# A change to a kernel

A Trainium2 kernel in raw Bass. Each change is traced through the code before it is run; then its result is given, and at the end why.

## The inputs

From the reference program:

~~~python
kernel_name = 'mk_gnn_ffn_d4_gnn_r32_4947c1'
~~~

The reference program's inputs, by name, type and shape:

~~~text
x: float32 [3125, 256]
src: int32 [50000]
dst: int32 [50000]
edge_weight: float32 [50000]
node_vec: float32 [3125]
L0_gnn_W: float32 [256, 256]
L0_ffn_gate_w: float32 [256, 8]
L0_ffn_gate_b: float32 [8]
L0_ffn_w1: float32 [8, 256, 1024]
L0_ffn_b1: float32 [8, 1024]
L0_ffn_w2: float32 [8, 1024, 256]
L0_ffn_b2: float32 [8, 256]
L1_gnn_W: float32 [3, 256, 256]
L1_gnn_b: float32 [3, 256]
L1_ffn_Wr: float32 [256, 8]
L1_ffn_W1s: float32 [256, 1024]
L1_ffn_b1s: float32 [1024]
L1_ffn_W2s: float32 [1024, 256]
L1_ffn_b2s: float32 [256]
L1_ffn_W1p: float32 [8, 256, 1024]
L1_ffn_b1p: float32 [8, 1024]
L1_ffn_W2p: float32 [8, 1024, 256]
L1_ffn_b2p: float32 [8, 256]
L2_gnn_W: float32 [256, 256]
L2_gnn_b: float32 [256]
L2_gnn_gamma: float32 [256]
L2_gnn_beta: float32 [256]
L2_ffn_router_w1: float32 [256, 128]
L2_ffn_router_b1: float32 [128]
L2_ffn_router_w2: float32 [128, 6]
L2_ffn_router_b2: float32 [6]
L2_ffn_expert_w1: float32 [6, 256, 256]
L2_ffn_expert_b1: float32 [6, 256]
L2_ffn_expert_w2: float32 [6, 256, 256]
L2_ffn_expert_b2: float32 [6, 256]
L2_ffn_expert_w3: float32 [6, 256, 256]
L2_ffn_expert_b3: float32 [6, 256]
L3_gnn_gat_w: float32 [256, 256]
L3_gnn_gat_a_src: float32 [4, 64]
L3_gnn_gat_a_tgt: float32 [4, 64]
L3_gnn_gat_b: float32 [256]
L3_gnn_ln_local_g: float32 [256]
L3_gnn_ln_local_b: float32 [256]
L3_gnn_ln_global_g: float32 [256]
L3_gnn_ln_global_b: float32 [256]
L3_gnn_ln2_g: float32 [256]
L3_gnn_ln2_b: float32 [256]
L3_gnn_in_proj_w: float32 [512, 256]
L3_gnn_conv_w: float32 [256, 4]
L3_gnn_conv_b: float32 [256]
L3_gnn_x_proj_w: float32 [48, 256]
L3_gnn_dt_proj_w: float32 [256, 16]
L3_gnn_dt_proj_b: float32 [256]
L3_gnn_A_log: float32 [256, 16]
L3_gnn_D_param: float32 [256]
L3_gnn_out_proj_w: float32 [256, 256]
L3_gnn_wl: float32 [256, 256]
L3_gnn_wg: float32 [256, 256]
L3_gnn_ff1_w: float32 [512, 256]
L3_gnn_ff1_b: float32 [512]
L3_gnn_ff2_w: float32 [256, 512]
L3_gnn_ff2_b: float32 [256]
L3_ffn_W1: float32 [256, 1024]
L3_ffn_b1: float32 [1024]
L3_ffn_Wg: float32 [1024, 8]
L3_ffn_bg: float32 [8]
L3_ffn_Wd: float32 [8, 1024, 256]
L3_ffn_bd: float32 [8, 256]
~~~

## The kernel

This version passes the check below. Parts that the changes do not touch are left out, as marked.

~~~python
from contextlib import ExitStack
import concourse.bass as bass
from concourse import mybir
ALU = mybir.AluOpType
ACT = mybir.ActivationFunctionType
F32 = mybir.dt.float32
# ... lines 7 to 12 stand in the diff
N_NODES = 3125
D = 256
KD = D // P
NT = (N_NODES + P - 1) // P
NP = NT * P
LAST = N_NODES - (NT - 1) * P
G = 5
NG = NT // G
N_EDGES = 50000
EP, EC = 125, 400
SLOT_TILES = (N_EDGES + NT * (P - 1)) // P
RING = 16
HALF = RING // 2
ST = (SLOT_TILES + RING - 1) // RING * RING
SP_ = ST + RING
# ... lines 28 to 31 left out
HEADS, STATES, TAPS, RANK = 4, 16, 4, 16
CH = 400
NCH = NP // CH
TC = 640
NTC = NP // TC
STEP = RING // 2
STEPS = ST // STEP
ROW = D + HEADS
DEAD = NP - 1
PARTS = 3
ds, ts = bass.ds, bass.ts
SEMAPHORES = {"hardware": range(124, 150), "engine": range(150, 250)}
ROW_DMAS = range(100, 100 + RING + 2)
class Phase:
# ... lines 46 to 50 left out
    def sem(self, name, kind="engine"):
        s = self.ctx.enter_context(self.nc.semaphore(f"{self.name}_{name}", next(self.free[kind])))
        self.nums.append(s.num)
        return s
    def sems(self, name, n, kind="engine"):
        return [self.sem(f"{name}{i}", kind) for i in range(n)]
    def row_dmas(self, n, each):
        return [RowDma(self.nc, j, each) for j in range(n)]
    def sb(self, name, shape, dt=F32):
        return self.ctx.enter_context(self.nc.sbuf_tensor(f"{self.name}_{name}", shape, dt))
    def ps(self, name, shape, dt=F32):
        return self.ctx.enter_context(self.nc.psum_tensor(f"{self.name}_{name}", shape, dt))
# ... lines 63 to 71 left out
        self.sem = nc.row_dma[j]
# ... lines 73 to 76 left out
class Chain:
    def __init__(self, eng, sem):
        self.eng, self.sem, self.n = eng, sem, 0
    def __call__(self, ins):
        self.n += 1
        ins.then_inc(self.sem, 1)
        self.eng.wait_ge(self.sem, self.n)
GROUP = 10
# ... lines 85 to 87 left out
COLUMNS = 4
SCATTERED = 240
def load_constants(nc, k, edges):
    with Phase(nc, "init") as ph:
# ... lines 92 to 94 left out
        with nc.Block() as b:
            @b.sync
            def _(sp):
                for (buf, source), s in zip(edges, ld):
                    sp.dma_start(buf[:, :], source).then_inc(s, 16)
                for s in ld:
                    sp.wait_ge(s, 16)
# ... lines 102 to 117 left out
            def _(g):
# ... lines 119 to 121 left out
                g.affine_select(out=k.ident[:, :], in_=k.ident[:, :], compare_op=ALU.not_equal, fill=1.0,
                                base=0, pattern=[[-1, P]], channel_multiplier=1).then_inc(gp, 1)
                g.affine_select(out=k.before[:, :], in_=k.before[:, :], compare_op=ALU.is_ge, fill=1.0,
                                base=0, pattern=[[-1, P]], channel_multiplier=1).then_inc(gp, 1)
# ... lines 126 to 139 left out
        self.k, self.lists = k, lists
        self.cleared, self.hot, self.away, self.stood, self.drawn, self.listed, self.chain, self.passed = (
            ph.sem("ss_" + n) for n in ("cleared", "hot", "away", "stood", "drawn", "listed", "chain", "passed"))
        self.zero = ph.sb("ss_zero", [EP, ST], BF16)
        self.lanes, self.tiles = ph.sb("ss_lanes", [EP, 2, HALF, P]), ph.sb("ss_tiles", [EP, 2, HALF, ST])
        self.row, self.none, self.lane = (ph.sb("ss_" + n, [P, ST]) for n in ("row", "none", "lane"))
        self.row_i, self.part = ph.sb("ss_row_i", [P, ST], I32), ph.sb("ss_part", [P, ST], I32)
        self.sums = ph.ps("ss_sums", [P, 512])
# ... lines 148 to 174 left out
        mm = pe.matmul(self.sums[:, 0:ST], self.lanes[:, b, j, :], self.tiles[:, b, j, :], start=False, stop=False)
# ... lines 176 to 181 left out
        gi, kl, _, _ = self.lists
# ... lines 183 to 188 left out
def sort_edges(nc, k, x, keys, wt, ns, by_src, by_dst, rec, vrow_dram, table, eps=1e-5):
    with Phase(nc, "es") as ph:
        xld, filled, back, vst = ph.sems("xld", 2, "hardware"), ph.sem("filled", "hardware"), ph.sem("back", "hardware"), ph.sem("vst", "hardware")
        stored = ph.sems("stored", G, "hardware")
        columns = [sum(c // HALF % 2 == h for c in range(SCATTERED)) for h in range(2)]
        placed, passed = [RowDma(nc, RING + h, 16 * columns[h]) for h in range(2)], ph.sem("passed")
        prepared, copied, dve, slots, split_keys = (ph.sem(n) for n in ("prepared", "copied", "dve", "slots", "split"))
        hot, ranked, counts, offsets, weighed, summed, marked, owned = (ph.sems(n, 2) for n in ("hot", "ranked", "counts", "offsets", "weighed", "summed", "marked", "owned"))
        oh_ready, used, hi_ready, lo_ready, away, drawn, moved_on = (ph.sem(n) for n in ("oh", "used", "hi", "lo", "away", "drawn", "onward"))
        valued, vturned, measured, rooted, root, rowed = (ph.sem(n) for n in ("valued", "vturned", "stats", "rooted", "root", "rowed"))
        C = EC - SCATTERED
# ... lines 200 to 203 left out
        got, none, lane_of, got_i, part = (work[:, 2 * n * ST:2 * (n + 1) * ST].bitcast(t) for n, t in enumerate((F32, F32, F32, I32, I32)))
        lane, tile, slot, tile_f = (ph.sb(n, [EP, EC]) for n in ("lane", "tile", "slot", "tile_f"))
        cnt, offb, nt_i, nt, endt, start = ph.sb("cnt", [EP, NT]), ph.sb("offb", [P, NT]), ph.sb("nt_i", [P, NT], I32), ph.sb("nt", [P, NT]), ph.sb("endt", [P, NT]), ph.sb("start", [P, NT])
        diag, first, begun = ph.sb("diag", [NT, NT]), ph.sb("first", [NT, 1]), ph.sb("begun", [NT, SP_])
# ... lines 208 to 211 left out
        ohl, ohw = (spare[:, COLUMNS * n:COLUMNS * (n + P)].rearrange("p (c n) -> p c n", n=P) for n in (ST, ST + P))
# ... lines 213 to 224 left out
        with nc.Block() as b:
# ... lines 226 to 263 left out
            def _(v):
# ... lines 265 to 299 left out
                def place(q, lane, tile):
                    v.wait_ge(summed[q], 1)
# ... lines 302 to 309 left out
                def high_hots(n):
                    cols = slice(n * CHUNK % EC, n * CHUNK % EC + CHUNK)
                    if n >= HIGH:
                        v.wait_ge(drawn, LOW + (n - HIGH + 1) * CHUNK // GROUP)
                    v.tensor_tensor(ohhi[:, ts(n % HIGH, CHUNK), :], k.iota[0:EP, 0:NT].unsqueeze(1).broadcast_to([EP, CHUNK, NT]),
                                    spread(hi[:, n * CHUNK // EC, cols], NT), ALU.is_equal).then_inc(hi_ready, 1)
                def column(i):
                    at, col = i % COLUMNS, SCATTERED + i
                    if i >= COLUMNS:
                        v.wait_ge(used, i - COLUMNS + 1)
                    v.tensor_scalar(oht[:, at, :], k.iota[0:EP, 0:ST], tile[:, col:col + 1], None, ALU.is_equal)
                    v.tensor_scalar(ohl[:, at, :], k.iota[0:EP, 0:P], lane[:, col:col + 1], val_s[:, i:i + 1], ALU.is_equal, ALU.mult)
                    v.tensor_scalar(ohw[:, at, :], k.iota[0:EP, 0:P], lane[:, col:col + 1], wt[:, col:col + 1], ALU.is_equal, ALU.mult).then_inc(oh_ready, 1)
# ... lines 323 to 332 left out
                place(0, lane[:, :], tile[:, :])
                c(v.scalar_tensor_tensor(slot[:, :], lane[:, :], float(ST), tile[:, :], ALU.mult, ALU.add))
                c(v.tensor_copy(tgt[:, :], slot[:, :]))
                v.sem_inc(slots, 1)
                tail = slice(SCATTERED, EC)
                c(v.tensor_copy(val_s[:, :], keys[1][:, tail]))
                c(v.scalar_tensor_tensor(val_s[:, :], val_s[:, :], float(P), lo[:, 0, tail], ALU.mult, ALU.add))
                c(v.tensor_scalar(val_s[:, :], val_s[:, :], 1.0, None, ALU.add))
# ... lines 341 to 346 stand in the diff
                v.wait_ge(xld[0], 16)
                gi, kl, wl, _ = by_src
                for i in range(2, C):
                    column(i)
# ... lines 351 to 354 left out
                    elif i == NT + 2:
# ... lines 356 to 358 left out
                        c(v.tensor_tensor(dif[:, :], st[:, :, 1], st[:, :, 4], ALU.subtract))
# ... lines 360 to 364 left out
                    elif RANK0 <= i <= RANK0 + NT:
                        rank_step(1, i - RANK0)
                    elif i == RANK0 + NT + 1:
                        count(1)
                    elif i == RANK0 + NT + 4:
# ... lines 370 to 392 left out
                    elif NORM0 < i <= NORM0 + NT:
                        t = i - NORM0 - 1
                        if t >= G:
                            v.wait_ge(stored[t % G], 16 * (t // G))
                        v.tensor_scalar(stage[:, t % G, :], k.x[:, t, :], mean[:, t:t + 1], rstd[:, t:t + 1], ALU.subtract, ALU.mult).then_inc(rowed, 1)
# ... lines 398 to 452 left out
            def _(pe):
# ... lines 454 to 465 left out
                def degrees(n):
# ... lines 467 to 469 left out
                    for j in range(GROUP):
                        col = n * GROUP + j
                        mm = pe.matmul(pdeg[:, q, 0:NT], ohlo[:, n % LOW, j, :], ohhi[:, col % (HIGH * CHUNK), :], start=col % EC == 0, stop=col % EC == EC - 1)
                    mm.then_inc(drawn, 1)
                def column(i):
# ... lines 475 to 529 left out
        tdone, evac, stored = ph.sems("tdone", G), ph.sems("evac", G), ph.sems("stored", G, "hardware")
# ... lines 531 to 569 left out
            def _(a):
                a.wait_ge(dve, NT + 7)
                a.activation(rstd[:, :], var[:, :], ACT.Sqrt).then_inc(root, 1)
                if dest is not None:
                    with a.Fori(0, NG) as i:
                        for j in range(G):
                            a.wait_ge(tdone[j], i + 1)
                            a.copy(dest[:, :, ds((i * G + j) * P, P)], pt[:, j, 0:D].rearrange("p (k n) -> p k n", k=KD)).then_inc(evac[j], 1)
# ... lines 578 to 589 left out
                def _(sp):
                    sp.dma_start(spill, k.x).then_inc(spilled, 16)
                    sp.wait_ge(spilled, 16)
            if table is not None:
                @b.sync
                def _(sp):
                    with sp.Fori(0, NG) as i:
                        for j in range(G):
                            sp.wait_ge(ready, i * G + j + 1)
                            sp.dma_start(table[ds((i * G + j) * P, P), 0:D], stage[:, j, :]).then_inc(stored[j], 16)
                    for s in stored:
                        sp.wait_ge(s, 16 * NG)
# ... lines 602 to 604 left out
def aggregate(nc, name, k, lists, table, acc, clear, second=None):
    gi, kl, wl, own = lists
    iters = ST // RING
    with Phase(nc, name) as ph:
        staged, landed, passed = ph.sem("staged"), ph.row_dmas(RING, 16 * iters), ph.sem("passed")
        oh_ready, summed, added = ph.sem("oh"), ph.sem("summed"), ph.sem("added")
        ix = ph.sb("ix", [P, RING], U32)
        rows, oh = ph.sb("rows", [P, RING, D]), ph.sb("oh", [P, RING, P])
        NB = 4
        pa = ph.ps("pa", [P, NB, 512])
        sort = SecondSort(ph, k, second) if second is not None else None
        split = SecondSort.HALVES // 2 if sort else 0
        with nc.Block() as b:
            @b.gpsimd
            def _(g):
                with g.Fori(0, iters) as i:
                    for j in range(RING):
                        if j % HALF == 0:
                            g.wait_ge(staged, 2 * i + j // HALF + 1)
                            g.sem_inc(passed, 1)
                        g.indirect_dma_start(rows[:, j, :], None, table,
                                             bass.IndirectOffsetOnAxis(ap=ix[:, j:j + 1], axis=0)).then_inc(landed[j].sem, 16)
            def one_hots(v, first, h):
                for j in range(h * HALF, (h + 1) * HALF):
                    col = first + j
# ... lines 630 to 636 left out
            def _(v):
                number = [v.alloc_register(f"{name}_tile{j}") for j in range(HALF)]
# ... lines 639 to 648 left out
                def sweep(i, sorting):
                    for h in range(2):
# ... lines 651 to 654 left out
                        for j in range(h * HALF, (h + 1) * HALF):
                            tile = tiles[j % HALF]
                            v.wait_ge(summed, i * RING + j + 1)
                            v.wait_ge(added, i * RING + j + NB)
                            v.tensor_tensor(acc[:, :, ts(tile, P)], acc[:, :, ts(tile, P)],
                                            pa[:, j % NB, 0:D].rearrange("p (k n) -> p k n", k=KD), ALU.add).then_inc(added, 1)
                        v.tensor_copy(ix[:, h * HALF:(h + 1) * HALF], gi[:, ds(i * RING + RING + h * HALF, HALF)]).then_inc(staged, 1)
# ... lines 662 to 672 left out
                def _(a):
                    sort.tile_hots(a)
            @b.tensor
            def _(pe):
                def sweep(i, sorting):
                    for j in range(RING):
                        landed[j].wait(pe, 16 * i + 16)
                        pe.wait_ge(oh_ready, i * RING + j + 1)
                        pe.wait_ge(added, i * RING + j + 1)
                        for q in range(KD):
                            mm = pe.matmul(pa[:, j % NB, q * P:(q + 1) * P], rows[:, j, q * P:(q + 1) * P], oh[:, j, :],
                                           start=True, stop=True)
                        mm.then_inc(summed, 1)
                        if sorting:
                            sort.column(pe, 2 * i + j // HALF, j // HALF, j % HALF)
                if split:
                    sort.begin(pe)
                    with pe.Fori(0, split) as i:
                        sweep(i, True)
                    sort.end(pe)
                    for i in range(split, iters):
                        sweep(i, False)
# ... lines 695 to 700 stand in the diff
        free, ready = ph.sems("free", G), ph.sem("ready")
        tdone, evac, stored = ph.sems("tdone", G), ph.sem("evac"), ph.sems("stored", G, "hardware")
        wsb = ph.sb("w", [P, KD, D])
        ast = ph.sb("ast", [P, G, KD, P])
        tmp, out = ph.sb("tmp", [P, G, D]), ph.sb("out", [P, G, D])
        bb = ph.sb("bb", [P, D])
        pz = ph.ps("pz", [P, G, 512])
        def slot(j):
# ... lines 709 to 711 left out
        with nc.Block() as b:
            @b.sync
            def _(sp):
# ... lines 715 to 717 left out
                if mode in ("next", "rows"):
                    with sp.Fori(0, NG) as i:
                        for j in range(G):
                            sp.wait_ge(ready, i * G + j + 1)
                            sp.dma_start(table[ds((i * G + j) * P, P), :], out[:, j, :]).then_inc(stored[j], 16)
                    for s in stored:
                        sp.wait_ge(s, 16 * NG)
            @b.scalar
            def _(a):
                with a.Fori(0, NG) as i:
                    for j in range(G):
                        a.wait_ge(mul[j], i)
                        a.copy(ast[:, j, :, :], acc[:, :, ds((i * G + j) * P, P)]).then_inc(inn[j], 1)
                    if mode == "next":
                        for j in range(G):
                            a.wait_ge(tdone[j], i + 1)
                            a.sem_inc(passed, 1)
                            a.copy(acc[:, :, ds((i * G + j) * P, P)], slot(j).rearrange("p (k n) -> p k n", k=KD)).then_inc(evac, 1)
# ... lines 736 to 794 left out
def logits(nc, name, k, hidden, w, bias, E, lg, act=None, w_in=None, b_in=None):
    C = NP // NG
    H = C // 2
    FT = hidden // P
    MB = min(4, 2 * FT)
    with Phase(nc, name) as ph:
        ld = ph.sem("ld", "hardware")
        mid, mid_act = ph.sem("mid"), ph.sem("mid_act")
        passed = ph.sem("passed")
# ... lines 804 to 807 left out
        if w_in is not None:
            win, bin_ = ph.sb("win", [P, KD, hidden]), ph.sb("bin", [P, FT])
            hs = ph.sb("hs", [P, 2, FT, H])
            pm = ph.ps("pm", [P, 4, 512])
# ... lines 812 to 814 left out
            def _(sp):
                sp.dma_start(wsb[:, :, :], w.rearrange("(f p) e -> p f e", p=P)).then_inc(ld, 16)
                if bias is not None:
                    sp.dma_start(bsb[:, :], bias.rearrange("(e a) -> e a", a=1)).then_inc(ld, 16)
                if w_in is not None:
                    sp.dma_start(win[:, :, :], w_in.rearrange("(k p) f -> p k f", p=P)).then_inc(ld, 16)
                    sp.dma_start(bin_[:, :], b_in).then_inc(ld, 16)
# ... lines 822 to 863 left out
            def _(v):
                with v.Fori(0, NG) as i:
                    v.wait_ge(tr, i + 1)
                    v.tensor_copy(lg[:, ds(i * G, G), :], pt[:, 0:G * E].rearrange("p (t e) -> p t e", e=E)).then_inc(put, 1)
# ... lines 868 to 881 left out
class SharedExpert:
    HALF = G * P // 2
# ... lines 884 to 889 left out
        self.ph, self.py = ph.ps("sh_ph", [P, 2, 512]), ph.ps("sh_py", [P, 2, 512])
        self.ld, self.raised, self.bent, self.given, self.added, self.biased = (
            ph.sem("sh_ld", "hardware"), ph.sem("sh_raised"), ph.sem("sh_bent"), ph.sem("sh_given"), ph.sem("sh_added"), ph.sem("sh_biased"))
    def load(self, sp):
        w1, b1, w2, b2 = self.weights
        sp.dma_start(self.w1[:, :, :], w1.rearrange("(k p) f -> p k f", p=P)).then_inc(self.ld, 16)
        sp.dma_start(self.b1[:, :], b1).then_inc(self.ld, 16)
        sp.dma_start(self.w2[:, :, :], w2.rearrange("(f p) n -> p f n", p=P)).then_inc(self.ld, 16)
        sp.dma_start(self.b2[:, :], b2.partition_broadcast(P)).then_inc(self.ld, 16)
# ... lines 899 to 934 left out
    def add(self, v):
        x = self.k.x
        for t in range(NT):
            v.wait_ge(self.given, t + 1)
            v.wait_ge(self.biased, t + 1)
            v.tensor_tensor(x[:, t, :], x[:, t, :], self.py[:, t % 2, 0:D], ALU.add).then_inc(self.added, 1)
def route(nc, name, k, lg, E, kind, nblocks, share=None, size=BLOCK, values=None):
    C = {"capacity": 1, "top1": 1, "shared": 2, "soft2": 2}[kind]
    EE = E
    N = C * NT
    SB = (EE * CAP_ROWS if kind == "capacity" else nblocks * size) // P
    with Phase(nc, name) as ph:
        dve, a_in, a_out, cnt, off = ph.sem("dve"), ph.sem("a_in"), ph.sem("a_out"), ph.sem("cnt"), ph.sem("off")
        hot, drawn, spread_out = ph.sem("hot"), ph.sem("drawn"), ph.sem("spread_out", "hardware")
# ... lines 949 to 951 left out
        before, tot, incl = (ph.sb(n, [P, N, EE]) for n in ("before", "tot", "incl"))
        nb_i, nb, endb, startb = ph.sb("nb_i", [P, EE], I32), ph.sb("nb", [P, EE]), ph.sb("endb", [P, EE]), ph.sb("startb", [P, EE])
        pos, base, kept, tgt = ph.sb("pos", [P, N]), ph.sb("base", [P, N]), ph.sb("kept", [P, N]), ph.sb("tgt", [P, N])
        slot_i, part, tile = ph.sb("slot_i", [P, N], I32), ph.sb("part", [P, N], I32), ph.sb("tile", [P, N])
        lane16, iota16, same = ph.sb("lane16", [P, N], BF16), ph.sb("iota16", [P, P], BF16), ph.sb("same", [P, N, SB], BF16)
        tiles, lanes = ph.sb("tiles", [P, N, 2, SB], BF16), ph.sb("lanes", [P, N, P], BF16)
        first, total = ph.sb("first", [P, NT]), ph.sb("total", [P, SB])
# ... lines 959 to 1056 left out
            def _(a):
                a.wait_ge(a_in, 1)
                a.activation(lg[:, :, :], lg[:, :, :], ACT.Exp).then_inc(a_out, 1)
                if kind == "soft2":
                    a.wait_ge(a_in, 2)
                    a.activation(k.coef[:, NT:2 * NT], k.coef[:, NT:2 * NT], ACT.Exp).then_inc(a_out, 1)
                if share is not None:
                    sh.bend(a)
# ... lines 1065 to 1092 left out
                def _(sp):
                    sp.dma_start(k.t[:, 0, :], values.partition_broadcast(P)).then_inc(spread_out, 16)
                    sp.wait_ge(spread_out, 16)
            if share is not None:
                @b.sync
                def _(sp):
                    sh.load(sp)
                @b.gpsimd
                def _(g):
                    sh.bias(g)
def expert_blocks(nc, name, k, table, ybuf, nblocks, hidden, last, size=BLOCK, rank=False):
# ... lines 1104 to 1106 left out
    NB, NR = 4, size // P
# ... lines 1108 to 1114 left out
    with Phase(nc, name) as ph:
        first = ph.sems("first", 2, "hardware")
# ... lines 1117 to 1119 left out
        stored, passed = ph.row_dmas(2, 16 * (nblocks // 2)), ph.sem("passed")
        xb, xt = ph.sb("xb", [P, 2, NR, D]), ph.sb("xt", [P, 2, KD, size])
        ws, bs = [], []
        for q, (w, _, _) in enumerate(hidden):
# ... lines 1124 to 1129 left out
        pt, phid, py = ph.ps("pt", [P, 2, 512]), ph.ps("phid", [P, NB, 512]), ph.ps("py", [P, 2, 512])
        ranks = NodeRanks(ph, k) if rank else None
        iters = nblocks // 2
        with nc.Block() as b:
            @b.sync
            def _(sp):
# ... lines 1136 to 1138 left out
                with sp.Fori(0, iters) as i:
                    for s in range(2):
                        B = i * 2 + s
# ... lines 1142 to 1151 left out
            def _(pe):
# ... lines 1153 to 1162 left out
                def block(i, s, more):
                    B = i * 2 + s
# ... lines 1165 to 1199 left out
            def _(a):
# ... lines 1201 to 1206 left out
                def block(i, s, more):
                    B = i * 2 + s
# ... lines 1209 to 1268 left out
    def __init__(self, acc, w, bias=None):
        self.acc, self.w, self.bias = acc, w, bias
    def begin(self, nc, k, ph):
        self.k = k
        self.ld, self.mul, self.added = ph.sem("ld", "hardware"), ph.sem("mul"), ph.sem("added")
# ... lines 1274 to 1277 left out
    def load(self, sp):
        sp.dma_start(self.wsb[:, :, :], self.w.rearrange("(k p) n -> p k n", p=P)).then_inc(self.ld, 16)
        if self.bias is not None:
            sp.dma_start(self.bb[:, :], self.bias.partition_broadcast(P)).then_inc(self.ld, 16)
# ... lines 1282 to 1308 left out
    RING = 16
# ... lines 1310 to 1314 left out
        self.once, self.added, self.passed = ph.sem("once"), ph.sem("added"), ph.sem("passed")
        self.rows = ph.sb("rows", [P, self.RING, self.choices, D])
# ... lines 1317 to 1337 left out
    TB, SLOTS = 3, 2 * G
# ... lines 1339 to 1347 left out
            stored = ph.sems("stored", SLOTS, "hardware")
# ... lines 1349 to 1359 left out
        groups = [range(sum(sizes[:g]), sum(sizes[:g + 1])) for g in range(len(sizes))]
# ... lines 1361 to 1386 left out
                def _(g):
                    source.fetch(g)
# ... lines 1389 to 1482 left out
        groups = [range(sum(sizes[:g]), sum(sizes[:g + 1])) for g in range(len(sizes))]
# ... lines 1484 to 1486 left out
            def _(g):
                source.fetch(g)
            @b.vector
            def _(v):
                for tiles in groups:
                    source.update(v, tiles)
            @b.sync
            def _(sp):
                for n, tiles in enumerate(groups):
                    first, end = tiles[0], min(tiles[-1] + 1, NT - 1)
                    sp.wait_ge(source.added, tiles[-1] + 1)
                    sp.dma_start(out[first * P:end * P, :].rearrange("(t p) d -> p t d", p=P), k.x[:, first:end, :]).then_inc(done[n], 16)
                sp.dma_start(out[(NT - 1) * P:N_NODES, :], k.x[0:LAST, NT - 1, :]).then_inc(done[-1], 16)
                for d in done:
                    sp.wait_ge(d, 16)
def batch_norm(nc, k, gamma, beta, eps=1e-5):
    with Phase(nc, "bn") as ph:
        ld, dve, summed, centred, squared, root = ph.sem("ld", "hardware"), ph.sem("dve"), ph.sem("summed"), ph.sem("centred"), ph.sem("squared"), ph.sem("root")
        gm, bt, mean, var = (ph.sb(n, [P, D]) for n in ("gm", "bt", "mean", "var"))
        sq = ph.sb("sq", [P, G, D])
        tmp, zero, cleared = ph.sb("tmp", [P, G, D]), ph.sb("zero", [P, D]), ph.sem("cleared")
        pm = ph.ps("pm", [P, 2, 512])
        with nc.Block() as b:
            @b.sync
            def _(sp):
                sp.dma_start(gm[:, :], gamma.partition_broadcast(P)).then_inc(ld, 16)
                sp.dma_start(bt[:, :], beta.partition_broadcast(P)).then_inc(ld, 16)
# ... lines 1514 to 1571 left out
def affine_norm(nc, name, k, src, gain, bias, dest, add, eps=1e-5, refill=None):
# ... lines 1573 to 1580 left out
            def _(sp):
                sp.dma_start(gb[:, :], gain.partition_broadcast(P)).then_inc(ld, 16)
                sp.dma_start(bb[:, :], bias.partition_broadcast(P)).then_inc(ld, 16)
                if refill is not None:
                    sp.dma_start(k.x, refill).then_inc(filled, 16)
                    sp.wait_ge(filled, 16)
# ... lines 1587 to 1623 left out
            def _(a):
                a.wait_ge(dve, NT + 7)
                a.activation(rstd[:, :], var[:, :], ACT.Sqrt).then_inc(root, 1)
def turn(nc, name, k, dest, rows=None, table=None):
# ... lines 1628 to 1635 left out
                def _(sp):
                    with sp.Fori(0, NG) as i:
                        for j in range(G):
                            sp.wait_ge(tdone[j], i)
                            sp.dma_start(stage[:, j, :], table[ds((i * G + j) * P, P), :]).then_inc(landed[j], 16)
            else:
                @b.vector
                def _(v):
                    with v.Fori(0, NG) as i:
                        for j in range(G):
                            v.wait_ge(tdone[j], i)
                            v.tensor_copy(stage[:, j, :], rows[:, ds(i * G + j, 1), :].rearrange("p a d -> p (a d)")).then_inc(staged, 1)
# ... lines 1648 to 1660 left out
            def _(a):
                with a.Fori(0, NG) as i:
                    for j in range(G):
                        a.wait_ge(tdone[j], i + 1)
                        a.copy(dest[:, :, ds((i * G + j) * P, P)], pt[:, j, 0:D].rearrange("p (k n) -> p k n", k=KD)).then_inc(evac[j], 1)
# ... lines 1666 to 1672 left out
            def _(a):
                with a.Fori(0, NG) as i:
                    for j in range(G):
                        a.wait_ge(tdone[j], i)
                        a.copy(stage[:, j, :, :], src[:, :, ds((i * G + j) * P, P)]).then_inc(staged, 1)
            @b.tensor
            def _(pe):
                with pe.Fori(0, NG) as i:
                    for j in range(G):
                        pe.wait_ge(staged, i * G + j + 1)
                        pe.wait_ge(evac[j], i)
                        for q in range(KD):
                            mm = pe.transpose(pt[:, j, q * P:(q + 1) * P], stage[:, j, q, :], k.ident[:, :])
                        mm.then_inc(tdone[j], 1)
            @b.vector
            def _(v):
                with v.Fori(0, NG) as i:
                    for j in range(G):
                        v.wait_ge(tdone[j], i + 1)
                        v.tensor_copy(rows[:, ds(i * G + j, 1), :].rearrange("p a d -> p (a d)"), pt[:, j, 0:D]).then_inc(evac[j], 1)
# ... lines 1693 to 1699 left out
            def _(a):
                with a.Fori(0, NCH // 2) as i:
                    for s in range(2):
                        a.wait_ge(landed[s], 16 * i + 16)
                        a.activation(z[:, s, :, :], z[:, s, :, :], ACT.Silu).then_inc(silu, 1)
# ... lines 1705 to 1715 left out
            def _(v):
                v.sem_inc(used, 2)
                with v.Fori(0, NCH // 2) as i:
                    for s in range(2):
                        v.wait_ge(silu, 2 * i + s + 1)
                        t = k.t[:, :, ds((2 * i + s) * CH, CH)]
                        v.tensor_tensor(t, t, z[:, s, :, :], ALU.mult).then_inc(used, 1)
# ... lines 1723 to 1725 left out
        staged, passed, added = ph.sem("staged"), ph.sem("passed"), ph.sem("added")
        ix, rows = ph.sb("ix", [P, G], U32), ph.sb("rows", [P, G, D])
        with nc.Block() as b:
            @b.gpsimd
            def _(g):
                with g.Fori(0, NG) as i:
                    for j in range(G):
                        g.wait_ge(staged, i * G + j + 1)
                        g.sem_inc(passed, 1)
                        g.indirect_dma_start(rows[:, j, :], None, table, bass.IndirectOffsetOnAxis(ap=ix[:, j:j + 1], axis=0)).then_inc(landed[j].sem, 16)
# ... lines 1736 to 1750 left out
        begun, risen, powered, told = ph.sem("begun"), ph.sem("risen"), ph.sem("powered"), ph.sem("told")
        first, tall, tops, gap = ph.sb("first", [1, STEPS]), ph.sb("tall", [1, NT, STEPS]), ph.sb("tops", [1, NT]), ph.sb("gap", [1, NT])
# ... lines 1753 to 1755 left out
            def _(sp):
                sp.dma_start(bb[:, :], bias.partition_broadcast(P)).then_inc(ld, 16)
# ... lines 1758 to 1787 left out
            def _(pe):
                pe.wait_ge(risen, 1)
                pe.matmul(pb[:, 0:NT], k.ones[0:1, :], gap[:, :], start=True, stop=True).then_inc(told, 1)
            @b.scalar
            def _(a):
                a.wait_ge(begun, 7)
                a.activation(gap[:, :], gap[:, :], ACT.Exp).then_inc(powered, 1)
                a.wait_ge(dve, 5 + HEADS)
                a.activation(low[:, :, :], low[:, :, :], ACT.Exp).then_inc(act, 1)
# ... lines 1797 to 1808 left out
            def _(sp):
                for dst, w in ((wls, wl), (wgs, wg), (w1s, w1), (w2s, w2)):
                    sp.dma_start(dst[:, :, :], w.rearrange("(k p) n -> p k n", p=P)).then_inc(ld, 16)
                sp.dma_start(b1s[:, :], b1).then_inc(ld, 16)
                sp.dma_start(b2s[:, :], b2).then_inc(ld, 16)
# ... lines 1814 to 1892 left out
        self.k, self.table, self.kl_rows, self.ag = k, table, kl_rows, ag
        self.gi, self.kl, _, self.own = lists
        self.landed = ph.row_dmas(2, 16 * STEP * (STEPS // 2))
        self.near = ph.sems("at_near", 2, "hardware")
        self.picked, self.hot, self.turned_hot, self.looked, self.joined, self.topped = (ph.sem("at_" + n) for n in ("picked", "hot", "turned_hot", "looked", "joined", "topped"))
        self.turned, self.risen, self.told, self.held, self.powered, self.fallen = (ph.sem("at_" + n) for n in ("turned", "risen", "told", "held", "powered", "fallen"))
        self.weighed, self.summed, self.added, self.chain, self.passed, self.asked, self.went = (ph.sem("at_" + n) for n in ("weighed", "summed", "added", "chain", "passed", "asked", "went"))
        self.ix = ph.sb("at_ix", [P, 2, STEP], U32)
        self.rows, self.oh = ph.sb("at_rows", [P, RING, ROW]), ph.sb("at_oh", [P, RING, P])
# ... lines 1902 to 1905 left out
        self.pa, self.gl, self.pm = ph.ps("at_pa", [P, 2, 512]), ph.ps("at_gl", [P, 2, 256]), ph.ps("at_pm", [P, 512])
# ... lines 1907 to 2060 left out
            def _(g):
                for t in range(NT):
                    g.indirect_dma_start(xs, bass.IndirectOffsetOnAxis(ap=k.rank[:, t:t + 1], axis=0), k.y[:, t, :], None).then_inc(placed.sem, 16)
                placed.wait(g, 16 * NT)
# ... lines 2065 to 2105 left out
def mamba_and_attention(nc, k, w, lists, kl_rows, drams):
# ... lines 2107 to 2111 left out
    HN = NP // 2
    with Phase(nc, "mx") as ph:
# ... lines 2114 to 2140 left out
        with nc.Block() as b:
# ... lines 2142 to 2196 left out
            def _(g):
                ga.gather(g)
# ... lines 2199 to 2410 left out
            def _(v):
# ... lines 2412 to 2480 left out
                for half in range(2):
                    before = preceding(C0 + 2, half)
# ... lines 2483 to 2534 left out
                with v.Fori(0, NTC) as t:
                    with v.Fori(0, STATES // 4) as n:
                        for p in range(2):
                            d = t * (STATES // 4) + n
                            pair = (t * (STATES // 4) + n) * 2 + p
                            before = preceding(d + N0, p)
# ... lines 2541 to 2557 left out
                end = (STEPS // 2 - 1, 1)
                ga.add(v, *end, ga.tiles(v, *end))
def attention_layer(nc, k, a, by_dst, source, drams):
    xs, ys, zs, bc, table, kl_rows, x_kept, y_kept = drams
# ... lines 2562 to 2564 left out
        def sb(name, shape, dt=F32):
            return ctx.enter_context(nc.sbuf_tensor(name, shape, dt))
# ... lines 2567 to 2584 left out
class Keep:
    pass
def program(nc, a, out):
    k = Keep()
    with ExitStack() as ctx:
        def sb(name, shape, dt=F32):
            return ctx.enter_context(nc.sbuf_tensor(name, shape, dt))
        def dram(name, shape, dt=F32):
            return nc.dram_tensor(name, shape, dt).ap()
        x_sb, y_sb, k.t = sb("x_sb", [P, KD * (NP + TAPS - 1)]), sb("y_sb", [P, NT * ROW]), sb("t_sb", [P, KD, NP])
# ... lines 2595 to 2598 left out
        k.ident, k.before, k.ones, k.onesmask = (sb(n, [P, P]) for n in ("ident", "before", "ones", "onesmask"))
        k.iota, k.onerow = sb("iota", [P, SP_]), sb("onerow", [P, EC])
        k.pnum, k.pnum_i, k.lastmask = sb("pnum", [P, 1]), sb("pnum_i", [P, 1], I32), sb("lastmask", [P, 1])
        k.dinv, k.deg_in, k.deg_out = sb("dinv", [P, NT]), sb("deg_in", [P, NT]), sb("deg_out", [P, NT])
        by_src = (sb("s_gi", [P, SP_], U32), sb("s_kl", [P, SP_]), sb("s_wl", [P, SP_]), sb("s_own", [1, SP_], I32))
        by_dst = (sb("d_gi", [P, SP_], U32), sb("d_kl", [P, SP_]), None, sb("d_own", [1, SP_], I32))
        k.lg, k.expert, k.small = sb("lg", [P, NT, 8]), sb("expert", [P, NT, 9]), sb("small", [P, NT])
# ... lines 2606 to 2611 stand in the diff
        nc.row_dma = [ctx.enter_context(nc.semaphore(f"row_dma{j}", n)) for j, n in enumerate(ROW_DMAS)]
        table = dram("table", (NP, D))
# ... lines 2614 to 2619 stand in the diff
        with nc.sbuf_tensor("src", [EP, EC], I32) as src, nc.sbuf_tensor("dst", [EP, EC], I32) as dst, nc.sbuf_tensor("wt", [EP, EC], F32) as wt, nc.sbuf_tensor("ns", [P, NT], F32) as ns:
# ... lines 2621 to 2632 stand in the diff
        nb = block_count(2 * N_NODES, 8)
# ... lines 2634 to 2640 stand in the diff
        logits(nc, "g5", k, P, a["L2_ffn_router_w2"], a["L2_ffn_router_b2"], 6, k.lg[:, :, 0:6], ACT.Relu, a["L2_ffn_router_w1"], a["L2_ffn_router_b1"])
        nb = block_count(2 * N_NODES, 6)
        route(nc, "r5", k, k.lg[:, :, 0:6], 6, "soft2", nb)
        expert_blocks(nc, "e5", k, table, ybuf, nb, [(a["L2_ffn_expert_w1"], a["L2_ffn_expert_b1"], ACT.Relu), (a["L2_ffn_expert_w2"], a["L2_ffn_expert_b2"], ACT.Relu)],
                      (a["L2_ffn_expert_w3"], a["L2_ffn_expert_b3"]))
        last = Gathered(ybuf[0:nb * BLOCK, :], 2)
        attention_layer(nc, k, a, by_dst, last, (xs, ys, zs, bc, heads, kl_rows, x_kept, y_kept))
# ... lines 2648 to 2691 left out
~~~

## The check

Each version is built for the chip and then run in the instruction-level simulator with its race detector on. The run must end, and the outputs must be finite and agree with the reference within bounds. A version can fail by a data race, a semaphore race, a deadlock, NaN or inf, wrong values, a read of memory that it has not written, or a refusal by the build. The simulator fills memory that was never written with NaN and refuses most reads of bytes that still belong to an earlier tile.

## Change 1, to the kernel above

~~~diff
--- before.py
+++ after.py
@@ -7,6 +7,8 @@
 BF16 = mybir.dt.bfloat16
 I32 = mybir.dt.int32
 U32 = mybir.dt.uint32
+U16 = mybir.dt.uint16
+F16 = mybir.dt.float16
 AX_X = mybir.AxisListType.X
 RMAX = bass.bass_isa.ReduceOp.max
 P = 128
@@ -341,6 +343,8 @@
                 column(0)
                 column(1)
                 owners(0, by_src)
+                c(v.tensor_copy(k.span[:, 0:1], first[:, :]))
+                c(v.scalar_tensor_tensor(diag[:, :], nt[0:NT, :], 1.0, k.ident[0:NT, 0:NT], ALU.mult, ALU.mult, accum_out=k.span[:, 1:2]))
                 split(1)
                 v.wait_ge(weighed[0], NT)
                 v.wait_ge(xld[1], 16)
@@ -695,6 +699,220 @@
                 else:
                     with pe.Fori(0, iters) as i:
                         sweep(i, False)
+class Tally:
+    ROWS = 4
+    GROUPS = (N_EDGES + NT * P * ROWS) // (P * ROWS)
+    WIDE = 4 * P
+    BANKS = (NP + WIDE - 1) // WIDE
+    BLANK = ST
+    RING = 4
+    @classmethod
+    def width(cls, a):
+        return min(cls.WIDE, NP - a * cls.WIDE)
+def tally_edges(nc, k, lists, counts):
+    gi, kl, _, _ = lists
+    ROWS, GROUPS, WIDE, BANKS, R = Tally.ROWS, Tally.GROUPS, Tally.WIDE, Tally.BANKS, Tally.RING
+    SLOTS, LEFT = GROUPS * ROWS, BANKS * P
+    with Phase(nc, "ty") as ph:
+        chain, drawn, cleared, hot, summed, taken, passed, numbered, stepped = (ph.sem(n) for n in ("chain", "drawn", "cleared", "hot", "summed", "taken", "passed", "numbered", "stepped"))
+        stored = ph.sems("stored", R, "hardware")
+        number, near = ph.sb("number", [P, LEFT], I32), ph.sb("near", [P, LEFT], F16)
+        part = ph.sb("part", [P, SP_], I32)
+        right, left, none = (ph.sb(n, [P, SP_]) for n in ("right", "left", "none"))
+        place, begun, slot = (ph.sb(n, [NT, SLOTS]) for n in ("place", "begun", "slot"))
+        groups_i, groups, first, end, shift, final = (ph.sb(n, [NT, 1], I32 if n == "groups_i" else F32) for n in ("groups_i", "groups", "first", "end", "shift", "final"))
+        column = ph.sb("column", [1, SLOTS], I32)
+        ohr, ohl = ph.sb("ohr", [P, 2, ROWS, WIDE], BF16), ph.sb("ohl", [P, 2, ROWS, LEFT], BF16)
+        new, snap = ph.sb("new", [P, 2, NP], U16), ph.sb("snap", [P, R, NP], U16)
+        pc, pm = ph.ps("pc", [P, BANKS, 512]), ph.ps("pm", [P, 512])
+        begin, rows = k.span[:, 0:1], k.span[:, 1:2]
+        rounds, BEHIND = GROUPS // R, 2
+        with nc.Block() as b:
+            @b.gpsimd
+            def _(g):
+                g.iota(number[:, :], pattern=[[1, LEFT]], base=0, channel_multiplier=0).then_inc(numbered, 1)
+            @b.sync
+            def _(sp):
+                def store(i, u):
+                    sp.wait_ge(stepped, i * R + u + 3)
+                    sp.sem_inc(passed, 1)
+                    sp.dma_start(counts[ds((i * R + u) * P, P), :], snap[:, u, :]).then_inc(stored[u], 16)
+                with sp.Fori(0, rounds) as i:
+                    for u in range(R):
+                        store(i, u)
+                for u in range(GROUPS % R):
+                    store(rounds, u)
+                for u in range(R):
+                    sp.wait_ge(stored[u], 16 * len(range(u, GROUPS, R)))
+            @b.vector
+            def _(v):
+                c = Chain(v, chain)
+                v.memset(snap[:, R - 1, :], 0).then_inc(stepped, 1)
+                v.sem_inc(stepped, 1)
+                c(v.tensor_scalar(groups[:, :], rows, float(ROWS - 1), None, ALU.add))
+                c(v.tensor_copy(groups_i[:, :], groups[:, :]))
+                c(v.tensor_scalar(groups_i[:, :], groups_i[:, :], 2, None, ALU.arith_shift_right))
+                c(v.tensor_copy(groups[:, :], groups_i[:, :]))
+                c(v.tensor_scalar(groups[:, :], groups[:, :], 1.0, None, ALU.max))
+                v.sem_inc(cleared, 1)
+                c(v.tensor_scalar(part[:, :], gi[:, :].bitcast(I32), WIDE - 1, None, ALU.bitwise_and))
+                c(v.tensor_copy(right[:, :], part[:, :]))
+                c(v.tensor_scalar(part[:, :], gi[:, :].bitcast(I32), 9, None, ALU.arith_shift_right))
+                c(v.tensor_copy(left[:, :], part[:, :]))
+                c(v.scalar_tensor_tensor(left[:, :], left[:, :], float(P), kl[:, :], ALU.mult, ALU.add))
+                c(v.tensor_scalar(none[:, :], kl[:, :], 0.0, 2.0 * WIDE, ALU.min, ALU.mult))
+                c(v.tensor_tensor(right[:, :], right[:, :], none[:, :], ALU.add))
+                v.wait_ge(numbered, 1)
+                c(v.tensor_copy(near[:, :], number[:, :]))
+                c(v.tensor_copy(place[:, :], number[0:NT, 0:SLOTS]))
+                v.wait_ge(drawn, 1)
+                c(v.tensor_scalar(first[:, :], pm[0:NT, 0:1], float(ROWS), None, ALU.mult))
+                c(v.tensor_tensor(end[:, :], first[:, :], rows, ALU.add))
+                c(v.tensor_tensor(shift[:, :], begin, first[:, :], ALU.subtract))
+                c(v.tensor_scalar(shift[:, :], shift[:, :], -float(Tally.BLANK), None, ALU.add))
+                c(v.tensor_tensor(final[:, :], pm[0:NT, 0:1], groups[:, :], ALU.add))
+                c(v.tensor_scalar(final[:, :], final[:, :], -1.0, None, ALU.add))
+                c(v.tensor_scalar(begun[:, :], place[:, :], first[:, :], None, ALU.is_ge))
+                c(v.tensor_scalar(slot[:, :], place[:, :], shift[:, :], None, ALU.add))
+                c(v.tensor_tensor(slot[:, :], slot[:, :], begun[:, :], ALU.mult))
+                c(v.scalar_tensor_tensor(slot[:, :], place[:, :], end[:, :], slot[:, :], ALU.is_lt, ALU.mult))
+                v.sem_inc(cleared, 1)
+                v.wait_ge(drawn, 3)
+                c(v.tensor_scalar(column[:, :], pc[0:1, 0, 0:SLOTS], float(Tally.BLANK), None, ALU.add))
+                c(v.tensor_copy(k.final[:, :], pc[0:1, 1, 0:NT]))
+                v.sem_inc(cleared, 1)
+                numbers = [v.alloc_register(f"ty_column{j}") for j in range(ROWS)]
+                def hots(i, u):
+                    h = u % 2
+                    n = i * R + u
+                    v.load(numbers, column[0:1, ds(n * ROWS, ROWS)])
+                    columns = [v.snap(r, min_val=0, max_val=SP_ - 1) for r in numbers]
+                    v.wait_ge(summed, BANKS * n + BANKS)
+                    for j, col in enumerate(columns):
+                        v.tensor_scalar(ohr[:, h, j, :], near[:, 0:WIDE], right[:, ds(col, 1)], None, ALU.is_equal).then_inc(hot, 1)
+                        v.tensor_scalar(ohl[:, h, j, :], near[:, :], left[:, ds(col, 1)], None, ALU.is_equal).then_inc(hot, 1)
+                def step(r, u):
+                    m = r * R + u
+                    v.wait_ge(taken, BANKS * m + 3 * BANKS)
+                    v.wait_ge(stepped, m + 2)
+                    v.wait_ge(stored[u], 16 * r)
+                    v.tensor_tensor(snap[:, u, :], snap[:, (u - 1) % R, :], new[:, u % 2, :], ALU.add).then_inc(stepped, 1)
+                def turn(r, groups=R):
+                    for u in range(groups):
+                        hots(r, u)
+                        if u >= BEHIND:
+                            step(r, u - BEHIND)
+                        elif not (isinstance(r, int) and r == 0):
+                            step(r - 1, u - BEHIND + R)
+                turn(0)
+                with v.Fori(0, rounds - 1) as i:
+                    turn(i + 1)
+                turn(rounds, GROUPS % R)
+                for m in range(GROUPS - BEHIND, GROUPS):
+                    step(m // R, m % R)
+            @b.scalar
+            def _(a):
+                a.sem_inc(taken, 2 * BANKS)
+                def take(i, u):
+                    n = i * R + u
+                    a.wait_ge(stepped, n + 1)
+                    a.sem_inc(passed, 1)
+                    for q in range(BANKS):
+                        w = Tally.width(q)
+                        a.wait_ge(summed, BANKS * n + 2 * BANKS + q + 1)
+                        a.copy(new[:, u % 2, q * WIDE:q * WIDE + w], pc[:, q, 0:w]).then_inc(taken, 1)
+                with a.Fori(0, rounds) as i:
+                    for u in range(R):
+                        take(i, u)
+                for u in range(GROUPS % R):
+                    take(rounds, u)
+            @b.tensor
+            def _(pe):
+                pe.sem_inc(summed, 2 * BANKS)
+                pe.wait_ge(cleared, 1)
+                pe.matmul(pm[0:NT, 0:1], k.before[0:NT, 0:NT], groups[:, :], start=True, stop=True).then_inc(drawn, 1)
+                pe.wait_ge(cleared, 2)
+                pe.matmul(pc[0:1, 0, 0:SLOTS], k.ones[0:NT, 0:1], slot[:, :], start=True, stop=True).then_inc(drawn, 1)
+                pe.matmul(pc[0:1, 1, 0:NT], final[:, :], k.ident[0:NT, 0:NT], start=True, stop=True).then_inc(drawn, 1)
+                pe.wait_ge(cleared, 3)
+                def add(i, u):
+                    n, h = i * R + u, u % 2
+                    for q in range(BANKS):
+                        w = Tally.width(q)
+                        pe.wait_ge(taken, BANKS * n + BANKS + q + 1)
+                        for j in range(ROWS):
+                            if q == 0:
+                                pe.wait_ge(hot, (n * ROWS + j) * 2 + 2)
+                            mm = pe.matmul(pc[:, q, 0:w], ohl[:, h, j, ts(q, P)], ohr[:, h, j, 0:w], start=j == 0, stop=j == ROWS - 1)
+                        mm.then_inc(summed, 1)
+                with pe.Fori(0, rounds) as i:
+                    for u in range(R):
+                        add(i, u)
+                for u in range(GROUPS % R):
+                    add(rounds, u)
+def dense_sums(nc, name, k, counts, table, acc):
+    W, R, DIFFS = NP // NG, 5, 4
+    H = W // 2
+    parts = ((0, 1), (1, 5), (5, 15), (15, NT))
+    with Phase(nc, name) as ph:
+        xld, near = ph.sems("xld", len(parts), "hardware"), ph.sems("near", R, "hardware")
+        diffed, multiplied, added, passed = (ph.sem(n) for n in ("diffed", "multiplied", "added", "passed"))
+        xs, cu, diff = ph.sb("xs", [P, NT, D]), ph.sb("cu", [P, R, W], U16), ph.sb("diff", [P, DIFFS, W])
+        pa = ph.ps("pa", [P, 2, 4, 512])
+        with nc.Block() as b:
+            @b.scalar
+            def _(a):
+                for (t, n), s in zip(parts, xld):
+                    a.dma_start(xs[:, t:n, :], table[t * P:n * P, :].rearrange("(t p) d -> p t d", p=P)).then_inc(s, 16)
+                for s in xld:
+                    a.wait_ge(s, 16)
+            @b.sync
+            def _(sp):
+                numbers = [sp.alloc_register(f"{name}_final{j}") for j in range(R)]
+                with sp.Fori(0, NG) as p:
+                    for s in range(NT):
+                        if s % R == 0:
+                            sp.load(numbers, k.final[0:1, s:s + R])
+                            slots = [sp.snap(r, min_val=0, max_val=Tally.GROUPS - 1) for r in numbers]
+                        sp.wait_ge(diffed, p * NT + s + 2)
+                        sp.sem_inc(passed, 1)
+                        sp.dma_start(cu[:, s % R, :], counts[ds(slots[s % R] * P, P), ds(p * W, W)]).then_inc(near[s % R], 16)
+            @b.vector
+            def _(v):
+                v.sem_inc(diffed, R)
+                def add(p):
+                    v.wait_ge(multiplied, NT * (p + 1))
+                    for h in range(KD):
+                        sums = acc[:, h, p * W:(p + 1) * W].rearrange("p (a n) -> p a n", a=2)
+                        v.tensor_tensor(sums, sums, pa[:, p % 2, 2 * h:2 * h + 2, 0:H], ALU.add).then_inc(added, 1)
+                for p in range(NG):
+                    for s in range(NT):
+                        m = p * NT + s
+                        v.wait_ge(near[s % R], 16 * (m // R + 1))
+                        if m >= DIFFS:
+                            v.wait_ge(multiplied, m - DIFFS + 1)
+                        if s:
+                            v.tensor_tensor(diff[:, m % DIFFS, :], cu[:, s % R, :], cu[:, (s - 1) % R, :], ALU.subtract).then_inc(diffed, 1)
+                        else:
+                            v.tensor_copy(diff[:, m % DIFFS, :], cu[:, 0, :]).then_inc(diffed, 1)
+                        if p and s == 2:
+                            add(p - 1)
+                add(NG - 1)
+            @b.tensor
+            def _(pe):
+                for p in range(NG):
+                    if p >= 2:
+                        pe.wait_ge(added, KD * (p - 1))
+                    for s in range(NT):
+                        m = p * NT + s
+                        if p == 0 and s in [t for t, _ in parts]:
+                            pe.wait_ge(xld[[t for t, _ in parts].index(s)], 16)
+                        pe.wait_ge(diffed, m + 1 + R)
+                        n = P if s < NT - 1 else LAST
+                        for h in range(KD):
+                            for q in range(2):
+                                mm = pe.matmul(pa[:, p % 2, 2 * h + q, 0:H], xs[0:n, s, ts(h, P)], diff[0:n, m % DIFFS, ts(q, H)], start=s == 0, stop=s == NT - 1)
+                        mm.then_inc(multiplied, 1)
 def transform(nc, name, k, acc, w, mode, bias=None, table=None):
     with Phase(nc, name) as ph:
         ld, inn, mul, fin, passed = ph.sems("ld", 2, "hardware"), ph.sems("inn", G), ph.sems("mul", G), ph.sem("fin"), ph.sem("passed")
@@ -2606,6 +2824,7 @@
         k.coef, k.back = sb("coef", [P, 3 * NT]), sb("back", [P, 3 * NT + G], U32)
         k.source = sb("source", [P, 64], U32)
         k.edge_lane, k.edge_tile, k.edge_value = (sb("edge_" + n, [EP, EC + HALF]) for n in ("lane", "tile", "value"))
+        k.span, k.final = sb("span", [NT, 2]), sb("final", [1, NT], I32)
         k.block_expert = sb("block_expert", [1, MAX_BLOCKS], I32)
         ybuf = dram("ybuf", (MAX_BLOCKS * BLOCK, D))
         RowDma.values.clear()
@@ -2614,6 +2833,7 @@
         rec = dram("rec", (P * ST, REC), I32)
         xs, ys, heads = dram("xs", (NP, D)), dram("ys", (NP, D)), dram("heads", (NP, ROW))
         x_kept, y_kept, kl_rows = dram("x_kept", (P, NT, D)), dram("y_kept", (P, NT, D)), dram("kl_rows", (SP_ * P,), BF16)
+        counts = dram("counts", (Tally.GROUPS * P, NP), U16)
         zs, bc, vrow = dram("zs", (P, KD, NP)), dram("bc", (2 * STATES, NP)), dram("vrow", (NP,))
         def edges(v):
             return v.rearrange("(p c) -> p c", c=EC)
@@ -2621,12 +2841,13 @@
             load_constants(nc, k, ((src, edges(a["src"])), (dst, edges(a["dst"])), (wt, edges(a["edge_weight"])), (ns, a["node_vec"])))
             sort_edges(nc, k, a["x"], (src, dst), wt, ns, by_src, by_dst, rec, vrow, table)
         aggregate(nc, "a0", k, by_src, table, k.t, True, by_dst)
+        tally_edges(nc, k, by_src, counts)
         refresh(nc, "t0", k, Transformed(k.t, a["L0_gnn_WT"]), table=table, keep=True, dest=k.t, gate=(a["L0_ffn_gate_w"], a["L0_ffn_gate_b"], 8, k.lg[:, :, 0:8]))
         route(nc, "r1", k, k.lg[:, :, 0:8], 8, "capacity", 16, values=vrow)
         expert_blocks(nc, "e1", k, table, ybuf, 16, [(a["L0_ffn_w1"], a["L0_ffn_b1"], ACT.Relu)], (a["L0_ffn_w2"], a["L0_ffn_b2"]), rank=True)
         refresh(nc, "c1", k, Gathered(ybuf[0:16 * BLOCK, :], 1), scale=k.dinv, table=table, dest=k.t)
         for l in range(3):
-            aggregate(nc, f"a2{l}", k, by_dst, table, k.t, False)
+            dense_sums(nc, f"a2{l}", k, counts, table, k.t)
             if l < 2:
                 transform(nc, f"t2{l}", k, k.t, a["L1_gnn_W"][l], "next", a["L1_gnn_b"][l], table)
         refresh(nc, "t22", k, Transformed(k.t, a["L1_gnn_W"][2], a["L1_gnn_b"][2]), table=table, keep=True, dest=k.t, gate=(a["L1_ffn_Wr"], None, 8, k.lg[:, :, 0:8]))
@@ -2634,7 +2855,7 @@
         route(nc, "r3", k, k.lg[:, :, 0:8], 8, "shared", nb, share=[a["L1_ffn_" + n][8] for n in ("W1", "b1", "W2", "b2")])
         expert_blocks(nc, "e3", k, table, ybuf, nb, [(a["L1_ffn_W1"], a["L1_ffn_b1"], ACT.Gelu)], (a["L1_ffn_W2"], a["L1_ffn_b2"]))
         refresh(nc, "c3", k, Gathered(ybuf[0:nb * BLOCK, :], 2), scale=k.dinv, table=table, dest=k.t)
-        aggregate(nc, "a4", k, by_dst, table, k.t, False)
+        dense_sums(nc, "a4", k, counts, table, k.t)
         transform(nc, "t4", k, k.t, a["L2_gnn_WT"], "keep", a["L2_gnn_b"])
         batch_norm(nc, k, a["L2_gnn_gamma"], a["L2_gnn_beta"])
         normalise(nc, "n5", k, table=table, keep=True, dest=k.t)
~~~

### Trace

1. The diff, hunk by hunk.
- Dtypes U16 and F16 are added.
- `sort_edges` gains two chained DVE writes into `k.span` columns 0 and 1. They read `first`, `nt` and `k.ident`, and overwrite `diag`.
- `Tally`/`tally_edges` is a new phase: PSUM `pc` (7 banks) and `pm` (1), rings `ohr`, `ohl`, `new`, `snap`, and DRAM `counts`.
- `dense_sums` is a new phase: `xs`, `cu`, `diff`, PSUM `pa` (8 banks).
- `program` adds `k.span`, `k.final` and `counts`, calls `tally_edges` after `a0`, and replaces four `aggregate(... by_dst ...)` calls.

2. Constants. NT=25, NP=3200, LAST=53, ST=416, SP_=432. GROUPS=(50000+12800)//512=122, BANKS=7, LEFT=896, SLOTS=488, rounds=30, remainder 2. Each tile needs max(1, ceil(rows/4)) groups, and the sum is at most (50000+25·512)/512, so 122 suffices.

3. Space. `pc`+`pm` = 14+2 KiB, and `pa` = 2·4·2 KiB = 16 KiB, so each phase fills PSUM exactly. `expert_blocks` already takes 2+4+2 banks, so no bank is held permanently. Tally's SBUF is about 81 KB, and the three large persistent buffers are about 77 KB. The printed persistent rest is some 25 KB, so the total is well under the roughly 208 KiB that the Trainium skill gives as usable.

4. `k.span`. Is it written before it is read? `c(v.tensor_copy(k.span[:, 0:1], first[:, :]))` and the `accum_out` line each wait through `Chain`, and this is a phase before `tally_edges`. The second extracts the diagonal of `nt`, one row count per partition, while `count(1)` comes later. The bodies of `owners` and of the other users of `diag` are left out; nothing printed reads `diag` elsewhere.

5. Group arithmetic. `before` is filled with 1 where p−f<0, so the matmul with `groups` gives an exclusive prefix. `slot` is place−first+begin−416 inside [first, end) and 0 outside. Summing over partitions and adding 416 gives the real column or BLANK. `final` is prefix+groups−1, transposed by `k.ident` into one row. Shapes: [1,488] and [1,25], each within one bank.

6. Is the count matrix the right way round? `val_s` combines `keys[1]`·P with `lo[:, 0]`, so `by_src` holds dst in `gi` and the src lane in `kl`. `left`=(gi>>9)·128+kl picks bank and lane, and `right`=gi&511 picks the column. The diff of snapshots gives count[src lane, dst], and `matmul(pa, xs, diff)` yields [feature, dst]. This is added into `acc`, the unweighted sum that the removed `by_dst` call formed. Values to 895 are exact in F16.

7. Empty slots. `none` turns kl=−1 into −1024, so `right` matches nothing. This requires negative `kl` in empty slots and in column 416. The lines filling those pads are left out, so the verdict cannot rest on them; `sort_edges` does name buffers `none`, and the lists are SP_ wide.

8. PE and DVE over `ohr`/`ohl`. PE starts `summed` at 14. `hots` n waits for 7n+7: n=0 wants 7, n=1 wants 14, n=2 wants 21, which is group 0 finished. Slot n%2 is therefore free. PE waits `hot` ≥ (4n+j)·2+2 in bank 0, which covers both writes of row j; later banks follow in program order. The last group, 121, wants at most 976 = 122·8.

9. PE and ACT over `pc`. ACT starts `taken` at 14. PE at group n, bank q waits 7n+7+q+1; for n=1 this is 14+q+1, the copy of group 0 bank q. ACT waits `summed` ≥ 7n+14+q+1, that bank's completion. Thus no bank is touched by two engines together. Setup use of banks 0 and 1 ends at `pe.wait_ge(cleared, 3)`.

10. `new` and `snap`. ACT overwrites `new[n%2]` after `stepped` ≥ n+1, i.e. 2+(n−2)+1, step n−2. Step m waits `taken` ≥ 7m+21, all banks of group m, and `stepped` ≥ m+2, step m−1. Slot u is reused after `stored[u]` ≥ 16r. SP stores after `stepped` ≥ n+3. Final waits are 31, 31, 30 and 30 times 16, matching 122 stores.

11. Can `stepped` be met by different increments? `v.memset(...).then_inc(stepped, 1)` is followed by an unwaited `v.sem_inc(stepped, 1)`. The Trainium skill (PSUM) says that a sequencer increment may fire before an earlier engine instruction finishes, so value 1 may come from either. Only take 0 waits for 1, and it needs no memory from either: `new[0]` is untouched. Every other wait wants 2 or more, which needs the memset's increment too. No data is exposed; a strict detector could still object to the ambiguity, so some doubt remains.

12. Loop seam and deadlock. `turn(0)` does hots 0–3 with steps 0 and 1; r=1 does hots 4, step 2, hots 5, step 3; `turn(30, 2)` does hots 120, 121 and steps 118, 119; steps 120 and 121 follow. Before hots n the DVE has issued step n−3, which needs hots n−3 and take n−3. Take n−3 needs step n−5. No wait points forward.

13. `dense_sums`, `cu` ring. `diffed` starts at 5. DMA m waits m+2 = 5+(m−4)+1, so diff m−4 is done, the last reader of the old slot m%5. DMA 4 waits 6, diff 0, which needs only DMA 0. `near[m%5]` ≥ 16(m//5+1) has one DMA in flight per semaphore; the last, m=124, wants 400. 25 is divisible by 5, so `s % R` equals m%5.

14. `diff` and `pa`. The DVE reuses `diff[m%4]` after `multiplied` ≥ m−3. PE waits `diffed` ≥ m+6, diff m itself. PE at p=2 waits `added` ≥ 2, both halves of `add(0)`, issued at p=1, s=2; p=4 waits 6, from `add(2)`. `add(p-1)` reads the other four banks than those PE fills. Each (h,q) has its own bank, so `start=s == 0` clears no other sum. `add(4)` wants 125, the last product. Both operands of the add are [128,2,320].

15. Inputs of `dense_sums`. `xs` loads in four parts, awaited at s=0, 1, 5, 15. The last tile multiplies only 53 rows. `counts` is fully stored and awaited in its own phase, and `k.final` ≤ 121 keeps the offset within 122·128 rows. Engines are legal: DMA touches no PSUM, GpSimd only `number`, and each vector instruction takes at most one PSUM tensor.

16. Weighing. Arithmetic, ring counts, bank sharing and progress all close. The riskiest new access is the DMA into `cu[:, s % R, :]`, closed by `sp.wait_ge(diffed, p * NT + s + 2)`. What remains is the unseen pad filling of `kl` and the ambiguous first value of `stepped`; neither is shown to fail. The forecast is a pass.

Verdict before the run: it passes the check (chance of passing: 77 in 100).

### Result

The version failed with a semaphore race.

~~~text
SemaphoreRace: Activation (I-6943) waits for semaphore $158 ty_stepped >= 1, which can be met by DVE (I-6327) (incremented it to 1) and also by DVE (I-6328) (incremented it to 2): on hardware the wait may pass after either.
~~~

## Trying a fix

Step 11 found this: Activation I-6943 is take 0's wait for `ty_stepped` >= 1, DVE I-6327 the `memset`, I-6328 the unwaited `v.sem_inc(stepped, 1)`. The repair must order I-6328 after I-6327's increment; one DVE wait there keeps every later threshold.

~~~diff
--- before.py
+++ after.py
@@ -749,4 +749,5 @@
                 c = Chain(v, chain)
                 v.memset(snap[:, R - 1, :], 0).then_inc(stepped, 1)
+                v.wait_ge(stepped, 1)
                 v.sem_inc(stepped, 1)
                 c(v.tensor_scalar(groups[:, :], rows, float(ROWS - 1), None, ALU.add))
~~~

With the wait, only the `memset` can bring `stepped` to 1, and the extra increment is ordered after it. Steps still wait for m + 2, so no count changes and no deadlock arises. The initial increments of `taken`, `summed` and `diffed` are each followed by a handshake before an engine instruction adds to them. The remaining risk is a second fault hidden behind the early stop, such as the unseen padding or the setup in `dense_sums`. Chance of passing: 80 in 100.

The patched version passed the check.

The run confirms that the order between the two increments was what the check asked for and that the check finds no second fault behind it; the patched version was not run on a chip. The wait cures the fault: 1 now comes from the `memset` alone. The data come out the same with or without it, since only take 0 waits for 1 and it needs nothing from the `memset`; what changes is that the order of the two increments is now fixed. The try's "must" is too strong. With `v.sem_inc(stepped, 1)` placed before the `memset`, 1 would come from the `sem_inc` alone and the `memset`'s increment would be ordered after it, which the rule also allows; that version was not run.

## Why change 1 failed

The check rejects a wait that different increments can meet, as its message says. Under the rule for waits for at least a count, an uncounted increment is safe when ordered after the wait or after the counted increments. `v.sem_inc(stepped, 1)` was ordered after neither: the Trainium skill (PSUM page) lets a sequencer increment fire before an earlier engine instruction completes. The whole phase is new, so nothing protected these lines before.

By the code, this wait exposes no data on a chip (not run). Take 0 writes the untouched `new[:, 0, ...]` and reads only `pc`, guarded by `summed`. Step 0, the first reader of the zeroed `snap`, waits for `m + 2` = 2, which needs both increments.

The trace in hindsight. Step 11 quoted the right pair and found the right wait, then closed the matter with "No data is exposed". It tested whether memory could be harmed, while the check's own list makes a semaphore race a failure by itself, beside a data race. It left "a strict detector could still object" as mere doubt.

The printed code decided it: two DVE increments of 1 without a wait between them, and `a.wait_ge(stepped, n + 1)` asking for at least 1 at n = 0.

Step 16's "neither is shown to fail" is false for the same reason. Step 11's finding that no data is exposed does hold, since every wait for 2 or more needs both increments. The recounted ring values in steps 8 to 10, 13 and 14 also stand.

To carry over. Where a change gives a semaphore a starting credit with a separate `sem_inc` after an engine instruction that increments the same semaphore, look for a wait whose value falls between the two increments. Such a wait is safe when the increment it does not count is ordered after the wait, or after the increments it counts. When it is ordered after neither and either of the two increments alone can meet the wait, this check rejects the wait even if neither outcome exposes data.
